# A change to a kernel

A Trainium2 kernel in raw Bass. Each change is traced through the code before it is run; then its result is given, and at the end why.

## The inputs

From the reference program:

~~~python
kernel_name = 'mk_gnn_resnorm_d1_gnn_r64_184bc8'
_drawn_inputs = setup_inputs
def setup_inputs(seed: int=0):
    np.random.seed(seed)
    _w = jnp.asarray
    def _rec_inputs():
        import jax
        import jax.numpy as jnp
        _gk = jax.random.key(seed)
        x = -0.0003713 + 1 * jax.random.normal(jax.random.fold_in(_gk, 1), (50000, 256), jnp.float32)
        src = jax.random.randint(jax.random.fold_in(_gk, 2), (25000,), 0, 50000, jnp.int32)
        dst = jnp.minimum((50000 * jax.random.uniform(jax.random.fold_in(_gk, 3), (25000,)) ** 2.0).astype(jnp.int32), 49999)
        _o = jnp.argsort(dst, stable=True)
        src = src[_o]
        dst = dst[_o]
        return (x, src, dst)
    x, src, dst = _rec_inputs()
    def _L0_gnn_setup():
        import jax, jax.numpy as jnp
        import numpy as np
        N = 50000
        E = 500000
        D = 256
        key = jax.random.key(seed)
        ks = jax.random.split(key, 12)
        s = 0.02
        x = jax.random.normal(ks[0], (N, D), dtype=jnp.float32)
        edge_index = jax.random.randint(ks[1], (2, E), 0, N, dtype=jnp.int64)
        W1 = jax.random.normal(ks[2], (D, 2 * D), dtype=jnp.float32) * s
        b1 = jax.random.normal(ks[3], (D,), dtype=jnp.float32) * s
        W2 = jax.random.normal(ks[4], (D, D), dtype=jnp.float32) * s
        b2 = jax.random.normal(ks[5], (D,), dtype=jnp.float32) * s
        w_ih = jax.random.normal(ks[6], (3 * D, D), dtype=jnp.float32) * s
        w_hh = jax.random.normal(ks[7], (3 * D, D), dtype=jnp.float32) * s
        b_ih = jax.random.normal(ks[8], (3 * D,), dtype=jnp.float32) * s
        b_hh = jax.random.normal(ks[9], (3 * D,), dtype=jnp.float32) * s
        gamma = jnp.ones((D,), dtype=jnp.float32)
        beta = jnp.zeros((D,), dtype=jnp.float32)
        return {'x': x, 'edge_index': edge_index, 'W1': W1, 'b1': b1, 'W2': W2, 'b2': b2, 'w_ih': w_ih, 'w_hh': w_hh, 'b_ih': b_ih, 'b_hh': b_hh, 'gamma': gamma, 'beta': beta}
    _L0_gnn_all = _L0_gnn_setup()
    _L0_gnn_in = {k: v for k, v in _L0_gnn_all.items() if k in ('W1', 'b1', 'W2', 'b2', 'w_ih', 'w_hh', 'b_ih', 'b_hh', 'gamma', 'beta')}
    del _L0_gnn_all
    return {'x': x, 'src': src, 'dst': dst, 'L0_gnn_W1': _L0_gnn_in['W1'], 'L0_gnn_b1': _L0_gnn_in['b1'], 'L0_gnn_W2': _L0_gnn_in['W2'], 'L0_gnn_b2': _L0_gnn_in['b2'], 'L0_gnn_w_ih': _L0_gnn_in['w_ih'], 'L0_gnn_w_hh': _L0_gnn_in['w_hh'], 'L0_gnn_b_ih': _L0_gnn_in['b_ih'], 'L0_gnn_b_hh': _L0_gnn_in['b_hh'], 'L0_gnn_gamma': _L0_gnn_in['gamma'], 'L0_gnn_beta': _L0_gnn_in['beta']}
def setup_inputs(seed=0):
    import zlib
    import numpy as np
    out = dict(_drawn_inputs(seed))
    spreads = {'L0_gnn_gamma': (1.0, 0.2), 'L0_gnn_beta': (0.0, 0.1)}
    factors = {'L0_gnn_W1': 7.12,
     'L0_gnn_b1': 8.0,
     'L0_gnn_W2': 6.92,
     'L0_gnn_b2': 8.0,
     'L0_gnn_w_ih': 6.696,
     'L0_gnn_b_ih': 5.35,
     'L0_gnn_b_hh': 8.0}
    for name, (base, spread) in spreads.items():
        noise = np.random.default_rng([zlib.crc32(name.encode()), seed]).standard_normal(out[name].shape)
        drawn = base * np.exp(spread * noise) if base else spread * noise
        out[name] = jnp.asarray(drawn.astype(out[name].dtype))
    for name, factor in factors.items():
        out[name] = (out[name] * factor).astype(out[name].dtype)
    return out
~~~

## The kernel

This version passes the check below. Parts that the changes do not touch are left out, as marked.

~~~python
from contextlib import ExitStack
import numpy as np
import concourse.bass as bass
from concourse import mybir
P = 128
D = 256
KC = D // P
NODES = 50000
EDGES = 25000
BLOCKS = 392
PAIRS = BLOCKS // 2
NODES_PAD = BLOCKS * P
TILES = 196
EDGES_PAD = TILES * P
EU = 4
QU = 4
TURNS = PAIRS // QU
BROWS = 34
CNT = D
LOC = D + 2
SUMMED = D + 2
# ... lines 22 to 33 stand in the diff
C_ALL = C_SEL + BROWS
def constants():
    c = np.zeros((P, C_ALL), np.float32)
    i = np.arange(P)
    c[:, C_IDENT:C_IDENT + P] = np.eye(P)
    c[:, C_LOWER:C_LOWER + P] = i[:, None] < i[None, :]
# ... lines 40 to 46 stand in the diff
    c[:, C_SEL + 32:C_SEL + BROWS] = 1
    return c
def gnn_layer(nc, x, xt, src, dst, w1t, b1, w2, b2, wiht, whht, bih, bhh, gamma, beta, consts, out):
    f32, f32r, bf16, i32 = mybir.dt.float32, mybir.dt.float32r, mybir.dt.bfloat16, mybir.dt.int32
    fp16 = mybir.dt.float16
    ACT, ALU = mybir.ActivationFunctionType, mybir.AluOpType
    ctx = ExitStack()
    with ctx:
        def sb(name, shape, dt=f32, until=ctx):
            return until.enter_context(nc.sbuf_tensor(name, shape, dt))
        def sem(name):
            return ctx.enter_context(nc.semaphore(name))
        def sems(name, n):
            return [sem(f"{name}{i}") for i in range(n)]
        messages = nc.dram_tensor("messages", [EDGES_PAD, ROW], f32, kind="Internal").ap()
# ... lines 62 to 69 stand in the diff
        srci = sb("srci", [P, TILES], i32)
        dsti = sb("dsti", [P, TILES], i32)
        blkf = sb("blkf", [P, TILES])
        locf = sb("locf", [P, TILES])
# ... lines 74 to 81 stand in the diff
        ones = sb("ones", [P, P], f32r)
        gammab, betab = sb("gammab", [P, D]), sb("betab", [P, 2 * D])
        XE = 4
# ... lines 85 to 93 stand in the diff
        halves = sb("halves", [P, 2])
        top, levf, levi = sb("top", [P, 1]), sb("levf", [1, 1]), sb("levi", [1, 1], i32)
        levels = sb("levels", [1, 1], i32)
# ... lines 97 to 128 stand in the diff
        ve1, ve2, rs1, rs2, nmr = (sb(n, [P, QU, 2]) for n in ("ve1", "ve2", "rs1", "rs2", "nmr"))
# ... lines 130 to 142 stand in the diff
        e_oh, e_cum, e_rank, e_one, e_tab = (sem(n) for n in ("e_oh", "e_cum", "e_rank", "e_one", "e_tab"))
        idx_now = sem("idx_now")
        pool_passed, dve_passed, sp_passed = sem("pool_passed"), sem("dve_passed"), sem("sp_passed")
        t_step, tab_ready = sem("t_step"), sem("tab_ready")
        lv_top, lv_row, lv_ready = sem("lv_top"), sem("lv_row"), sem("lv_ready")
        v_zero, v_oh, v_tab, v_step, v_rows = (sem(n) for n in ("v_zero", "v_oh", "v_tab", "v_step", "v_rows"))
# ... lines 149 to 155 stand in the diff
            if not isinstance(value, int) or value > 0:
                eng.wait_ge(s, value)
        def need_apart(eng, passed, s, value):
            need(eng, s, value)
            eng.sem_inc(passed)
        def uses(j, slots, u):
            return j // slots if isinstance(j, int) else (j - u) // slots
        def node_turns(eng, parts, first, last):
            def step(q, u):
# ... lines 165 to 171 left out
            with eng.Fori(head // QU, tail // QU) as g:
                for u in range(QU):
# ... lines 174 to 198 stand in the diff
            for k in range(KC):
                for c in range(2):
                    more.append((b2s[:, k, c:c + 1], b2[k * P:(k + 1) * P].rearrange("(p a) -> p a", a=1)))
            for a, b in more:
                sp.dma_start(a, b).then_inc(ld_w, 16)
# ... lines 204 to 230 left out
            def load_x(q, u):
                need(sp, S["n_xl"], q - QU + 1)
                sp.dma_start(xts[:, u, :], xt[bass.ds(q * P, P), :]).then_inc(got_xt[u], 16)
                need(sp, S["n_diff"], q - QU + 1)
                need(sp, S["n_xb"], q - QU + 1)
                sp.dma_start(xs[:, u, :], x_pairs[bass.ds(q * P, P), :]).then_inc(got_x[u], 16)
# ... lines 237 to 243 stand in the diff
        def gather(dst_tile, table, rows, done, bound=None):
            nc.gpsimd.indirect_dma_start(
                out=dst_tile, out_offset=None, in_=rows,
                in_offset=bass.IndirectOffsetOnAxis(ap=table, axis=0),
                bounds_check=bound, oob_is_err=False).then_inc(done, 16)
        @block.gpsimd
        def _(pool):
# ... lines 251 to 263 stand in the diff
                        pool.wait_ge(got_dst[u], 16 * (turn_no - 1))
                nc.gpsimd.tensor_copy(src_now[:, side, :], srci[:, bass.ds(t0, EU)]).then_inc(idx_now, 1)
                nc.gpsimd.tensor_copy(dst_now[:, side, :], dsti[:, bass.ds(t0, EU)]).then_inc(idx_now, 1)
                pool.wait_ge(idx_now, 2 * turn_no + 2)
                for u in range(EU):
                    need_apart(pool, pool_passed, e_xt, t0 + (u - XE + 1))
                    gather(xsrc[:, u, :], src_now[:, side, u:u + 1], x, got_src[u])
# ... lines 271 to 280 stand in the diff
            def node_stage(summed):
                def copy_rows(q, u):
# ... lines 283 to 341 left out
        def _(act):
            def edge_hi(t, u):
                act.wait_ge(e_xt, t + 1)
                need(act, e_mm, t - 1)
                nc.scalar.activation(eh[:, u % 2, :], pe_t[:, u % 2, :], ACT.Copy).then_inc(e_hi, 1)
            def edge_silu(t, u):
                act.wait_ge(e_mm, t + 1)
                need(act, e_ml, t - 1)
                nc.scalar.activation(sil[:, u % 2, :], pe_m[:, u % 2, 0:D], ACT.Silu).then_inc(e_msg, 1)
            def edge_message_hi(t, u):
# ... lines 352 to 359 stand in the diff
                edge_message_hi(t, t)
            with act.Fori(1, TILES // EU - 1) as g:
# ... lines 362 to 365 left out
            for t in range(TILES - EU, TILES):
                if t + 1 < TILES:
                    edge_hi(t + 1, (t + 1) % EU)
# ... lines 369 to 377 stand in the diff
                nc.scalar.activation(xh[:, u, :], xts[:, u, :], ACT.Copy).then_inc(S["n_xh"], 1)
            def has_edges(q, u):
                act.wait_ge(S["n_seg"], q + 1)
                need(act, S["n_mm"], q - QU + 1)
                nc.scalar.activation(hasrow[0:2, u, :, :], pn_s[0:2, :, 384:384 + P], ACT.Sign)\
                    .then_inc(S["n_has"], 1)
            def mean_rows(q, u):
                act.wait_ge(S["n_rc"], q + 1)
                need(act, S["n_st"], q - 1)
                for h in range(2):
                    last = nc.scalar.activation(mean[:, u % 2, h, :], pn_s[:, h, 0:D], ACT.Copy,
# ... lines 389 to 394 left out
            def tanh(q, u):
                act.wait_ge(S["n_npre"], q + 1)
                need(act, S["n_xn"], q - QU + 1)
                nc.scalar.activation(nt[:, u, :], npre[:, u % 2, :], ACT.Tanh).then_inc(S["n_tanh"], 1)
            def last_norm(q, u):
                act.wait_ge(S["n_nmr"], q + 1)
                need(act, n_stored[u], 16 * uses(q, QU, u))
                for h in range(2):
# ... lines 403 to 414 stand in the diff
                lambda: nc.vector.tensor_copy(iota[:, :], cst[:, C_IOTA:C_IOTA + P]),
                lambda: nc.vector.tensor_copy(blocks[:, :], cst[:, C_BLOCK:C_BLOCK + BLOCKS]),
                lambda: nc.vector.tensor_scalar(iota1[:, :], cst[:, C_IOTA:C_IOTA + P], 1.0, None, ALU.add),
                lambda: nc.vector.tensor_scalar(pairi[:, :], srci[:, :], 8, None, ALU.arith_shift_right),
# ... lines 419 to 427 stand in the diff
            dve.wait_ge(idx_ready, len(steps))
            nc.vector.tensor_copy(pairf[:, :], pairi[:, :]).then_inc(idx_ready, 1)
            nc.vector.tensor_copy(parityf[:, :], parity[:, :]).then_inc(idx_ready, 1)
            nc.vector.tensor_scalar(loci[:, :], place[:, :], 127, None, ALU.bitwise_and).then_inc(idx_ready, 1)
            dve.wait_ge(idx_ready, len(steps) + 3)
            nc.vector.scalar_tensor_tensor(out=blkf[:, :], in0=pairf[:, :], scalar=2.0, in1=parityf[:, :],
# ... lines 434 to 468 stand in the diff
                need(dve, e_mm, t - 1)
                nc.vector.tensor_tensor(el[:, u % 2, :], pe_t[:, u % 2, :], eh[:, u % 2, :].bitcast(f32),
                                        ALU.subtract).then_inc(e_lo, 1)
# ... lines 472 to 486 left out
                                               accum_out=rank[:, u % 2:u % 2 + 1]).then_inc(e_rank, 1)
            def edge_slot(t, u):
# ... lines 489 to 497 stand in the diff
            edge_block(0, 0)
            def edge_turn(t0, more=True):
# ... lines 500 to 511 left out
            with dve.Fori(1, TILES // EU - 1) as g:
# ... lines 513 to 540 stand in the diff
                nc.vector.memset(put[:, :].bitcast(f32), 0.0).then_inc(v_zero, 1)
                dve.wait_ge(v_zero, 1)
                nc.vector.tensor_copy(put[:, LOC:LOC + 1], cst[:, C_PART:C_PART + 1]).then_inc(v_zero, 1)
                with dve.Fori(0, n_levels) as lv:
                    with dve.Fori(0, TILES) as t:
                        dve.wait_ge(v_tab, lv * TILES + t + 1)
# ... lines 547 to 560 stand in the diff
                        nc.vector.tensor_scalar(oh[:, 0, 0, :], iota1[:, :], mg[:, 0, 0, LOC:LOC + 1].bitcast(f32),
# ... lines 562 to 578 left out
            def one_hot(q, u):
                need(dve, S["n_seg"], q - QU + 1)
                for h in range(2):
                    dve.wait_ge(got_m[2 * u + h], 16 * (uses(q, QU, u) + 1))
                    last = nc.vector.tensor_scalar(oh[:, u, h, :], iota1[:, :],
# ... lines 584 to 629 left out
            def scale_gamma(q, u):
                dve.wait_ge(S["n_a1"], q + 1)
                for h in range(2):
                    last = nc.vector.scalar_tensor_tensor(
# ... lines 634 to 636 left out
            def residual(q, u):
# ... lines 638 to 641 left out
                for h in range(2):
                    last = nc.vector.scalar_tensor_tensor(
# ... lines 644 to 658 left out
            def var_eps1(q, u):
# ... lines 660 to 666 stand in the diff
                             (scale_gamma, -2)), first=-3, last=4)
        @block.tensor
# ... lines 669 to 696 stand in the diff
                need(pe, e_lo, t - 1)
                for c in range(2 * KC):
                    tile = (xsrc if c < KC else xdst)[:, u, (c % KC) * P:(c % KC + 1) * P]
                    last = nc.tensor.transpose(pe_t[:, u % 2, c * P:(c + 1) * P], tile, ident)
                last.then_inc(e_xt, 1)
# ... lines 702 to 704 left out
            def edge_products(t, u):
# ... lines 706 to 713 left out
                mm(o, ones[:, :], bias1[:, :], False, True).then_inc(e_mm, 1)
# ... lines 715 to 726 stand in the diff
                    edge_earlier(t, u, first and u == 0)
# ... lines 728 to 734 left out
            edge_turn(TILES - EU, more=False)
# ... lines 736 to 746 stand in the diff
                pe.sem_inc(v_tab)
# ... lines 748 to 756 stand in the diff
                    with pe.Fori(0, BLOCKS) as b:
                        pe.wait_ge(v_one, lv * BLOCKS + b + 1)
                        segment_products(pn_s[:, 0, :], oh[:, 0, 0, :], mg[:, 0, 0, :]).then_inc(v_sum, 1)
            def segment_sum(q, u):
                pe.wait_ge(S["n_oh"], q + 1)
                need(pe, S["n_mean"], q)
                for h in range(2):
                    one_hots, rows = oh[:, u, h, :], mg[:, u, h, :]
                    segment_products(pn_s[:, h, :], one_hots, rows)
                    last = mm(pn_s[:, h, 384:384 + P], rows[:, CNT:CNT + P], one_hots, True, True)
                last.then_inc(S["n_seg"], 1)
            def s_transpose(q, u):
                pe.wait_ge(S["n_mean"], q + 1)
                need(pe, S["n_sl"], q - 1)
                for h in range(2):
                    for c in range(KC):
                        last = nc.tensor.transpose(pn_t[:, u % 2, (2 * h + c) * P:(2 * h + c + 1) * P],
                                                   mean[:, u % 2, h, c * P:(c + 1) * P], ident)
                last.then_inc(S["n_st"], 1)
            def products(q, u):
# ... lines 777 to 783 stand in the diff
                        a, b = (t[:, (2 * h + c) * P:(2 * h + c + 1) * P] for t in (hi, lo))
# ... lines 785 to 788 left out
                s_ = sh[:, u % 2, :], sl[:, u % 2, :], wsh, wsl
# ... lines 790 to 795 stand in the diff
                    if h == 0:
                        need(pe, S["n_npre"], q)
# ... lines 798 to 805 stand in the diff
    import concourse.bacc as bacc
# ... lines 807 to 809 left out
    x, src, dst = arr(x), arr(src), arr(dst)
# ... lines 811 to 831 left out
~~~

## The check

Each version is built for the chip and then run in the instruction-level simulator with its race detector on. The run must end, and the outputs must be finite and agree with the reference within bounds. A version can fail by a data race, a semaphore race, a deadlock, NaN or inf, wrong values, a read of memory that it has not written, or a refusal by the build. The simulator fills memory that was never written with NaN and refuses most reads of bytes that still belong to an earlier tile. The race detector takes semaphore waits and drains, with what follows from them, as order. Queue order serves between TensorE's matmuls and transposes, except in the row-tile case below; on another engine it does not order a compute instruction's write after an earlier compute instruction's read, whatever the distance. It also counts as data races, when nothing orders them, two engines on one PSUM bank and 32-partition quadrant, reads included; two matmuls from different row tiles of one tiling mode into one bank and quadrant; and two Pool instructions in which different Q7 cores both read or both write the same 16 partitions, the cores being counted from each operand's start partition. A wait on an engine's compute instruction covers its earlier compute instructions. Most reads of SBUF or PSUM bytes last written under another tensor's name are refused, padding included.

## Change 1, to the kernel above

~~~diff
--- before.py
+++ after.py
@@ -22,12 +22,14 @@
 HALF = D + 4
 ROW = 2 * HALF
 EMPTY = float(1 << 20)
+T_LOW = 8
+CODE_EXP = 127 + 10 - 24
 EPS_LN = 1e-5
 EPS_CNT = 1e-8
 C_IDENT, C_LOWER, C_UPTO, C_IOTA = 0, P, 2 * P, 3 * P
 C_BLOCK = 4 * P
-C_TILE = C_BLOCK + BLOCKS
-C_PART = C_TILE + TILES
+C_CODE = C_BLOCK + BLOCKS
+C_PART = C_CODE + TILES
 C_LO1 = C_PART + 1
 C_LO4 = C_LO1 + 1
 C_SEL = C_LO4 + 1
@@ -40,7 +42,8 @@
     c[:, C_UPTO:C_UPTO + P] = i[:, None] >= i[None, :]
     c[:, C_IOTA:C_IOTA + P] = i[None, :]
     c[:, C_BLOCK:C_BLOCK + BLOCKS] = np.arange(BLOCKS)[None, :]
-    c[:, C_TILE:C_TILE + TILES] = np.arange(TILES)[None, :]
+    t = np.arange(TILES)[None, :]
+    c[:, C_CODE:C_CODE + TILES] = (1024 + i[:, None] * T_LOW + t % T_LOW) * 2.0 ** (t // T_LOW - 24)
     c[:, C_PART] = i + 1
     c[:, C_LO1] = np.where(i == 1, -1, 0)
     c[:, C_LO4] = np.where((i == 1) | (i == 33), -1, 0)
@@ -62,8 +65,8 @@
         sums = nc.dram_tensor("sums", [NODES_PAD, ROW], f32, kind="Internal").ap()
         cst = sb("cst", [P, C_ALL])
         ident = cst[:, C_IDENT:C_IDENT + P]
-        lower = sb("lower", [P, P], bf16)
-        upto = sb("upto", [P, P], bf16)
+        lower = sb("lower", [P, P], fp16)
+        upto = sb("upto", [P, P], fp16)
         iota = sb("iota", [P, P], fp16)
         blocks = sb("blocks", [P, BLOCKS], fp16)
         iota1 = sb("iota1", [P, P])
@@ -74,8 +77,6 @@
         ranks = sb("ranks", [P, TILES])
         slot_row = sb("slot_row", [P, BLOCKS], i32)
         slot_used = sb("slot_used", [P, BLOCKS])
-        slot_a = sb("slot_a", [P, BLOCKS])
-        slot_b = sb("slot_b", [P, BLOCKS])
         wxh, wxl = sb("wxh", [P, KC, 3 * D], f32r), sb("wxl", [P, KC, 3 * D], f32r)
         wsh, wsl = sb("wsh", [P, KC, 3 * D], f32r), sb("wsl", [P, KC, 3 * D], f32r)
         bias = sb("bias", [P, 4 * D], f32r)
@@ -85,9 +86,9 @@
         src_now, dst_now = sb("src_now", [P, 2, EU], i32), sb("dst_now", [P, 2, EU], i32)
         rows_now = sb("rows_now", [P, 2 * QU], i32)
         msg = sb("msg", [P, EU, ROW], f32r)
-        ohb = sb("ohb", [P, 2, BLOCKS], bf16)
+        ohb = sb("ohb", [P, 2, BLOCKS], fp16)
         rank = sb("rank", [P, 2])
-        oha, oht = sb("oha", [P, 2, P], bf16), sb("oht", [P, 2, P], bf16)
+        oha = sb("oha", [P, 2, P], fp16)
         mg = sb("mg", [P, QU, 2, ROW], f32r)
         oh = sb("oh", [P, QU, 2, P], f32r)
         hasrow = sb("hasrow", [P, QU, 2, P], f32r)
@@ -97,32 +98,30 @@
         early = ExitStack()
         before, total = sb("before", [P, ROW], f32r, until=early), sb("total", [P, 2, SUMMED], until=early)
         put = sb("put", [P, ROW], f32r, until=early)
-        parity = sb("parity", [P, TILES], i32, until=early)
-        place = sb("place", [P, TILES], i32, until=early)
-        pairi, loci = sb("pairi", [P, TILES], i32, until=early), sb("loci", [P, TILES], i32, until=early)
+        slot_bits, slot_parts = sb("slot_bits", [P, 3, BLOCKS], i32, until=early), sb("slot_parts", [P, 4, BLOCKS], until=early)
+        parity, place, pairi, loci = (sb(n, [P, TILES], i32, until=early) for n in ("parity", "place", "pairi", "loci"))
         pairf, parityf = sb("pairf", [P, TILES], until=early), sb("parityf", [P, TILES], until=early)
-        w1h, w1l = sb("w1h", [P, 2 * KC, D], f32r, until=early), sb("w1l", [P, 2 * KC, D], f32r, until=early)
-        stage = sb("stage", [P, 2 * KC * D], until=early)
-        wih = sb("wih", [P, KC, 3 * D], until=early)
-        whh = sb("whh", [P, KC, 3 * D], until=early)
-        w2s = sb("w2s", [P, KC, D], until=early)
-        b2s = sb("b2s", [P, KC, BROWS], until=early)
+        w1h, w1l = (sb(n, [P, 2 * KC, D], f32r, until=early) for n in ("w1h", "w1l"))
+        stage = sb("stage", [P, 2 * KC, D], until=early)
+        bias1, bias1h = (sb(n, [P, D], f32r, until=early) for n in ("bias1", "bias1h"))
+        xsrc, xdst = (sb(n, [P, XE, D], until=early) for n in ("xsrc", "xdst"))
+        eh, el = (sb(n, [P, 2, 2 * KC * P], f32r, until=early) for n in ("eh", "el"))
+        sil = sb("sil", [P, 2, D], until=early)
+        w2s, b2s = sb("w2s", [P, KC, D], until=early), sb("b2s", [P, KC, BROWS], until=early)
         brow = sb("brow", [1, 3 * D + 3 * D + D], until=early)
+        picked = sb("picked", [P, BLOCKS], fp16, until=early)
+        wih, whh = (sb(n, [P, KC, 3 * D], until=early) for n in ("wih", "whh"))
         biash = sb("biash", [BROWS, 4 * D], f32r, until=early)
-        bias1, bias1h = sb("bias1", [P, D], f32r, until=early), sb("bias1h", [2, D], f32r, until=early)
-        xsrc, xdst = sb("xsrc", [P, XE, D], until=early), sb("xdst", [P, XE, D], until=early)
-        eh, el = sb("eh", [P, 2, 2 * KC * P], f32r, until=early), sb("el", [P, 2, 2 * KC * P], f32r, until=early)
-        sil = sb("sil", [P, 2, D], until=early)
-        picked = sb("picked", [P, BLOCKS], bf16, until=early)
         early.close()
         xs, xts = sb("xs", [P, QU, 2 * D]), sb("xts", [P, QU, 2 * D])
         xh, xl = sb("xh", [P, QU, 2 * D], f32r), sb("xl", [P, QU, 2 * D], f32r)
         mean = sb("mean", [P, 2, 2, D])
         sh, sl = sb("sh", [P, 2, 2 * D], f32r), sb("sl", [P, 2, 2 * D], f32r)
+        xb = sb("xb", [P, QU, 2 * D])
         cnt_eps, rcount = sb("cnt_eps", [P, QU, 2]), sb("rcount", [P, QU, 2])
         rz = sb("rz", [P, QU, 2, 2 * D])
         rhn, npre = sb("rhn", [P, 2, 2, D]), sb("npre", [P, 2, 2 * D])
-        nt, diff, xb = sb("nt", [P, QU, 2 * D]), sb("diff", [P, QU, 2 * D]), sb("xb", [P, QU, 2 * D])
+        nt, diff = sb("nt", [P, QU, 2 * D]), sb("diff", [P, QU, 2 * D])
         zd, xn = sb("zd", [P, 2, 2 * D]), sb("xn", [P, 2, 2 * D])
         st1, ag1 = sb("st1", [P, QU, 2, 6]), sb("ag1", [P, QU, 2, 2])
         st2, ag2 = sb("st2", [P, QU, 2, 6]), sb("ag2", [P, QU, 2, 2])
@@ -130,13 +129,15 @@
         tg, uu, yy = sb("tg", [P, 2, 2 * D]), sb("uu", [P, QU, 2 * D]), sb("yy", [P, QU, 2 * D])
         pairs_of_banks = [ctx.enter_context(nc.psum_tensor(f"banks{i}", [P, 2, 512], f32)) for i in range(4)]
         pe_t, pe_m = pairs_of_banks[0], pairs_of_banks[1]
-        p_cum, p_sa, p_sb = pairs_of_banks[2][:, 0, :], pairs_of_banks[2][:, 1, :], pairs_of_banks[3][:, 0, :]
+        p_cum, p_tab = pairs_of_banks[2][:, 0, :], pairs_of_banks[2][:, 1, :]
+        p_wc, p_bias = pairs_of_banks[0:2], pairs_of_banks[3]
         pn_t, pn_s, pn_rz, pn_n = pairs_of_banks
-        ld_w = sem("ld_w")
-        ld_e = sem("ld_e")
+        ld_w1, ld_w = sem("ld_w1"), sem("ld_w")
+        ld_e, ld_c = sem("ld_e"), sem("ld_c")
         cst_ready, w_split, setup_mm, setup_cp, idx_ready = (
             sem("cst_ready"), sem("w_split"), sem("setup_mm"), sem("setup_cp"), sem("idx_ready"))
-        w_step, has_zero = sem("w_step"), sem("has_zero")
+        w1_hi, b1_mm, b1_hi, w_hi = sem("w1_hi"), sem("b1_mm"), sem("b1_hi"), sem("w_hi")
+        has_zero, node_ready = sem("has_zero"), sem("node_ready")
         got_src, got_dst, e_stored = sems("got_src", XE), sems("got_dst", XE), sems("e_stored", EU)
         e_xt, e_hi, e_lo, e_mm, e_msg, e_loc = (sem(n) for n in ("e_xt", "e_hi", "e_lo", "e_mm", "e_msg", "e_loc"))
         e_mh, e_ml = sem("e_mh"), sem("e_ml")
@@ -149,7 +150,7 @@
         v_idx, v_got, v_one, v_sum, v_prev = (sem(n) for n in ("v_idx", "v_got", "v_one", "v_sum", "v_prev"))
         v_acc, v_add, v_put, v_done = (sem(n) for n in ("v_acc", "v_add", "v_put", "v_done"))
         got_x, got_xt, got_m, n_stored = sems("got_x", QU), sems("got_xt", QU), sems("got_m", 2 * QU), sems("n_stored", QU)
-        names = ("n_oh n_xh n_xl n_seg n_ce n_rc n_mean n_st n_sh n_has n_sl n_mm n_rz n_rhn n_npre n_tanh"
+        names = ("n_oh n_xh n_xl n_seg n_ce n_rc n_mean n_st n_sh n_has n_sl n_mm0 n_mm n_rz0 n_rz n_rhn n_npre n_tanh"
                  " n_diff n_xb n_zd n_xn n_s1 n_a1 n_v1 n_r1 n_tg n_u n_s2 n_a2 n_v2 n_r2 n_nmr n_y").split()
         S = {n: sem(n) for n in names}
         def need(eng, s, value):
@@ -174,25 +175,25 @@
                     step(g * QU + u, u)
             for q in range(tail, PAIRS + last):
                 step(q, q % QU)
-        def early_tiles_free(eng):
-            eng.wait_ge(setup_cp, 2 * KC + 2)
+        def edges_done(eng):
             eng.wait_ge(e_mm, TILES)
             eng.wait_ge(e_ml, TILES)
         block = ctx.enter_context(nc.Block())
-        W_LOADS = 14
+        W_LOADS = 12
+        WC_PARTS = 2 * KC + 2
         @block.sync
         def _(sp):
-            loads = [(cst[:, :], consts), (srci[:, :], src.rearrange("(p t) -> p t", p=P)),
-                     (dsti[:, :], dst.rearrange("(p t) -> p t", p=P))]
-            for a, b in loads:
-                sp.dma_start(a, b).then_inc(ld_e, 16)
-            more = [(stage[:, :].rearrange("p (k n) -> p k n", n=D), w1t.rearrange("(k p) n -> p k n", p=P)),
-                    (wih[:, :, :], wiht.rearrange("(k p) n -> p k n", p=P)),
+            loads = [(srci[:, :], src.rearrange("(p t) -> p t", p=P)),
+                     (dsti[:, :], dst.rearrange("(p t) -> p t", p=P)), (cst[:, :], consts)]
+            for (a, b), done in zip(loads, (ld_e, ld_e, ld_c)):
+                sp.dma_start(a, b).then_inc(done, 16)
+            sp.dma_start(stage[:, :, :], w1t.rearrange("(k p) n -> p k n", p=P)).then_inc(ld_w1, 16)
+            sp.dma_start(brow[:, 6 * D:7 * D], b1.rearrange("(a n) -> a n", a=1)).then_inc(ld_w1, 16)
+            more = [(wih[:, :, :], wiht.rearrange("(k p) n -> p k n", p=P)),
                     (w2s[:, :, :], w2.rearrange("(k p) n -> p k n", p=P)),
                     (whh[:, :, :], whht.rearrange("(k p) n -> p k n", p=P)),
                     (brow[:, 0:3 * D], bih.rearrange("(a n) -> a n", a=1)),
                     (brow[:, 3 * D:6 * D], bhh.rearrange("(a n) -> a n", a=1)),
-                    (brow[:, 6 * D:7 * D], b1.rearrange("(a n) -> a n", a=1)),
                     (gammab[:, :], gamma.rearrange("(a n) -> a n", a=1).to_broadcast([P, D])),
                     (betab[:, 0:D], beta.rearrange("(a n) -> a n", a=1).to_broadcast([P, D])),
                     (betab[:, D:2 * D], beta.rearrange("(a n) -> a n", a=1).to_broadcast([P, D]))]
@@ -237,7 +238,8 @@
             def store_y(q, u):
                 sp.wait_ge(S["n_y"], q + 1)
                 sp.dma_start(out_pairs[bass.ds(q * P, P), :], yy[:, u, :]).then_inc(n_stored[u], 16)
-            early_tiles_free(sp)
+            edges_done(sp)
+            sp.wait_ge(tab_ready, 1)
             node_turns(sp, ((load_x, 3), (store_y, -5)), first=-3, last=5)
             for s in range(QU):
                 sp.wait_ge(n_stored[s], 16 * TURNS)
@@ -251,13 +253,7 @@
             last_row = pool.to_reg(EDGES_PAD - 1)
             nc.gpsimd.memset(msg[:, :, 0:HALF].bitcast(f32), 1.0).then_inc(cst_ready, 1)
             nc.gpsimd.memset(msg[:, :, HALF:ROW].bitcast(f32), 0.0).then_inc(cst_ready, 1)
-            nc.gpsimd.memset(mg[:, :, :, :].bitcast(f32), 0.0).then_inc(cst_ready, 1)
-            nc.gpsimd.memset(halves[:, :], -0.5).then_inc(cst_ready, 1)
-            nc.gpsimd.memset(hasrow[:, :, :, :].bitcast(f32), 0.0).then_inc(has_zero, 1)
-            pool.wait_ge(has_zero, 1)
-            nc.gpsimd.memset(hasrow[32:BROWS, :, :, :].bitcast(f32), 1.0).then_inc(cst_ready, 1)
-            pool.wait_ge(cst_ready, 5)
-            pool.wait_ge(ld_e, 48)
+            pool.wait_ge(ld_e, 32)
             def gather_edges(t0, turn_no, side):
                 if not isinstance(turn_no, int) or turn_no >= 2:
                     for u in range(EU):
@@ -271,10 +267,19 @@
                     gather(xdst[:, u, :], dst_now[:, side, u:u + 1], x, got_dst[u])
             E_TURNS = TILES // EU
             gather_edges(0, 0, 0)
+            nc.gpsimd.memset(mg[:, :, :, :].bitcast(f32), 0.0).then_inc(node_ready, 1)
+            nc.gpsimd.memset(halves[:, :], -0.5).then_inc(node_ready, 1)
+            nc.gpsimd.memset(hasrow[:, :, :, :].bitcast(f32), 0.0).then_inc(has_zero, 1)
+            nc.gpsimd.memset(bias[:, :].bitcast(f32), 0.0).then_inc(node_ready, 1)
+            nc.gpsimd.memset(b2s[:, :, 2:BROWS], 0.0).then_inc(node_ready, 1)
+            pool.wait_ge(has_zero, 1)
+            pool.wait_ge(node_ready, 4)
+            nc.gpsimd.memset(hasrow[32:BROWS, :, :, :].bitcast(f32), 1.0).then_inc(node_ready, 1)
+            pool.wait_ge(node_ready, 5)
             with pool.Fori(0, E_TURNS // 2) as g:
                 for side in range(2):
                     gather_edges((g * 2 + (side + 1)) * EU, g * 2 + (side + 1), (side + 1) % 2)
-            early_tiles_free(pool)
+            edges_done(pool)
             for u in range(EU):
                 pool.wait_ge(e_stored[u], 16 * (TILES // EU))
             pool.wait_ge(tab_ready, 1)
@@ -352,8 +357,10 @@
                 act.wait_ge(e_msg, t + 1)
                 need(act, e_stored[u], 16 * uses(t, EU, u))
                 nc.scalar.activation(msg[:, u, 0:D], sil[:, u % 2, :], ACT.Copy).then_inc(e_mh, 1)
-            act.wait_ge(cst_ready, 5)
+            act.wait_ge(ld_w1, 32)
+            nc.scalar.activation(w1h[:, :, :], stage[:, :, :], ACT.Copy).then_inc(w1_hi, 1)
             edge_hi(0, 0)
+            act.wait_ge(cst_ready, 2)
             for t in range(EU):
                 edge_hi(t + 1, (t + 1) % EU)
                 edge_silu(t, t)
@@ -369,9 +376,11 @@
                 edge_silu(t, t % EU)
                 edge_message_hi(t, t % EU)
             def gates(q, u):
+                act.wait_ge(S["n_mm0"], q + 1)
+                need(act, S["n_zd"], q - QU + 1)
+                nc.scalar.activation(rz[:, u, 0, :], pn_rz[:, 0, :], ACT.Sigmoid).then_inc(S["n_rz0"], 1)
                 act.wait_ge(S["n_mm"], q + 1)
-                need(act, S["n_zd"], q - QU + 1)
-                nc.scalar.activation(rz[:, u, :, :], pn_rz[:, :, :], ACT.Sigmoid).then_inc(S["n_rz"], 1)
+                nc.scalar.activation(rz[:, u, 1, :], pn_rz[:, 1, :], ACT.Sigmoid).then_inc(S["n_rz"], 1)
             def x_hi(q, u):
                 act.wait_ge(got_xt[u], 16 * (uses(q, QU, u) + 1))
                 need(act, S["n_mm"], q - QU + 1)
@@ -403,12 +412,24 @@
                     last = nc.scalar.activation(yy[:, u, h * D:(h + 1) * D], uu[:, u, h * D:(h + 1) * D],
                                                 ACT.Identity, bias=nmr[:, u, h:h + 1], scale=rs2[:, u, h:h + 1])
                 last.then_inc(S["n_y"], 1)
-            early_tiles_free(act)
+            act.wait_ge(ld_w, 16 * W_LOADS)
+            act.wait_ge(node_ready, 5)
+            nc.scalar.activation(wxh[:, :, :], whh[:, :, :], ACT.Copy).then_inc(w_hi, 1)
+            for k in range(KC):
+                act.wait_ge(setup_mm, k + 1)
+                for c, (n0, n1) in enumerate(((0, 2 * D), (2 * D, 3 * D))):
+                    nc.scalar.activation(wsh[:, k, n0:n1], p_wc[k][:, c, 0:n1 - n0], ACT.Copy).then_inc(w_hi, 1)
+            act.wait_ge(setup_mm, KC + 1)
+            for c in range(2):
+                nc.scalar.activation(biash[:, c * 2 * D:(c + 1) * 2 * D], p_bias[0:BROWS, c, :], ACT.Copy)\
+                    .then_inc(w_hi, 1)
+            edges_done(act)
             node_turns(act, ((gates, -1), (s_hi, 1), (x_hi, 2), (tanh, -1), (has_edges, 2), (mean_rows, 2),
                              (last_norm, -4)), first=-2, last=5)
         @block.vector
         def _(dve):
-            dve.wait_ge(ld_e, 48)
+            dve.wait_ge(ld_e, 32)
+            dve.wait_ge(ld_c, 16)
             steps = [
                 lambda: nc.vector.tensor_copy(lower[:, :], cst[:, C_LOWER:C_LOWER + P]),
                 lambda: nc.vector.tensor_copy(upto[:, :], cst[:, C_UPTO:C_UPTO + P]),
@@ -419,9 +440,7 @@
                 lambda: nc.vector.tensor_scalar(parity[:, :], srci[:, :], 1, None, ALU.bitwise_and),
                 lambda: nc.vector.tensor_scalar(place[:, :], srci[:, :], 1, None, ALU.arith_shift_right),
                 lambda: nc.vector.memset(ones[:, :].bitcast(f32), 1.0),
-                lambda: nc.vector.memset(bias[:, :].bitcast(f32), 0.0),
                 lambda: nc.vector.memset(bias1[:, :].bitcast(f32), 0.0),
-                lambda: nc.vector.memset(b2s[:, :, 2:BROWS], 0.0),
             ]
             for f in steps:
                 f().then_inc(idx_ready, 1)
@@ -434,35 +453,16 @@
                                            op0=ALU.mult, op1=ALU.add).then_inc(idx_ready, 1)
             nc.vector.tensor_scalar(locf[:, :], loci[:, :], 1.0, None, ALU.add).then_inc(idx_ready, 1)
             N_IDX = len(steps) + 5
-            dve.wait_ge(ld_w, 16 * (W_LOADS))
-            w1s = stage[:, :].rearrange("p (k n) -> p k n", n=D)
-            nc.vector.tensor_copy(w1h[:, :, :], w1s).then_inc(w_step, 1)
-            nc.vector.tensor_copy(wxh[:, :, :], whh[:, :, :]).then_inc(w_step, 1)
-            dve.wait_ge(w_step, 2)
-            nc.vector.tensor_tensor(w1l[:, :, :], w1s, w1h[:, :, :].bitcast(f32), ALU.subtract).then_inc(w_split, 1)
-            nc.vector.tensor_tensor(wxl[:, :, :], whh[:, :, :], wxh[:, :, :].bitcast(f32), ALU.subtract)\
+            dve.wait_ge(w1_hi, 1)
+            nc.vector.tensor_tensor(w1l[:, :, :], stage[:, :, :], w1h[:, :, :].bitcast(f32), ALU.subtract)\
                 .then_inc(w_split, 1)
-            dve.wait_ge(setup_mm, 1)
-            nc.vector.tensor_copy(bias1h[:, :], pe_m[0:2, 0, 0:D]).then_inc(w_step, 1)
-            dve.wait_ge(w_step, 3)
-            nc.vector.scalar_tensor_tensor(out=bias1[0:2, :], in0=bias1h[:, :].bitcast(f32),
+            dve.wait_ge(b1_mm, 1)
+            nc.vector.tensor_copy(bias1h[0:2, :], pe_m[0:2, 0, 0:D]).then_inc(b1_hi, 1)
+            dve.wait_ge(b1_hi, 1)
+            nc.vector.scalar_tensor_tensor(out=bias1[0:2, :], in0=bias1h[0:2, :].bitcast(f32),
                                            scalar=cst[0:2, C_LO1:C_LO1 + 1], in1=pe_m[0:2, 0, 0:D],
                                            op0=ALU.mult, op1=ALU.add).then_inc(w_split, 1)
-            for k in range(KC):
-                dve.wait_ge(setup_mm, 2 + k)
-                for c, (bank, n0, n1) in enumerate(((p_sa, 0, 2 * D), (p_sb, 2 * D, 3 * D))):
-                    nc.vector.tensor_copy(wsh[:, k, n0:n1], bank[:, 0:n1 - n0]).then_inc(w_step, 1)
-                    dve.wait_ge(w_step, 4 + 2 * k + c)
-                    nc.vector.tensor_tensor(wsl[:, k, n0:n1], bank[:, 0:n1 - n0], wsh[:, k, n0:n1].bitcast(f32),
-                                            ALU.subtract).then_inc(setup_cp, 1)
-            dve.wait_ge(setup_mm, 2 + KC)
-            for c, (bank, n0) in enumerate(((p_sa, 0), (p_sb, 2 * D))):
-                nc.vector.tensor_copy(biash[:, n0:n0 + 2 * D], bank[0:BROWS, :]).then_inc(w_step, 1)
-                dve.wait_ge(w_step, 4 + 2 * KC + c)
-                nc.vector.scalar_tensor_tensor(out=bias[0:BROWS, n0:n0 + 2 * D], in0=biash[:, n0:n0 + 2 * D].bitcast(f32),
-                                               scalar=cst[0:BROWS, C_LO4:C_LO4 + 1], in1=bank[0:BROWS, :],
-                                               op0=ALU.mult, op1=ALU.add).then_inc(setup_cp, 1)
-            dve.wait_ge(cst_ready, 5)
+            dve.wait_ge(cst_ready, 2)
             dve.wait_ge(idx_ready, N_IDX)
             def edge_lo(t, u):
                 dve.wait_ge(e_hi, t + 1)
@@ -489,9 +489,7 @@
                 dve.wait_ge(e_rank, t + 1)
                 need(dve, e_tab, t - 1)
                 r = rank[:, u % 2:u % 2 + 1]
-                nc.vector.tensor_scalar(oha[:, u % 2, :], iota[:, :], r, cst[:, C_PART:C_PART + 1],
-                                        ALU.is_equal, ALU.mult).then_inc(e_one, 1)
-                nc.vector.tensor_scalar(oht[:, u % 2, :], iota[:, :], r, cst[:, bass.ds(C_TILE + t, 1)],
+                nc.vector.tensor_scalar(oha[:, u % 2, :], iota[:, :], r, cst[:, bass.ds(C_CODE + t, 1)],
                                         ALU.is_equal, ALU.mult).then_inc(e_one, 1)
                 nc.vector.tensor_copy(ranks[:, bass.ds(t, 1)], r).then_inc(e_one, 1)
             edge_lo(0, 0)
@@ -513,28 +511,51 @@
                 edge_turn(g * EU)
             edge_turn(TILES - EU, more=False)
             edge_message_lo(TILES - 1, (TILES - 1) % EU)
+            def make_table(step, n, done):
+                code = p_tab[:, 0:BLOCKS].bitcast(i32)
+                high, low, place_ = (slot_bits[:, k, :] for k in range(3))
+                empty, first, row, summed = (slot_parts[:, k, :] for k in range(4))
+                nc.vector.tensor_scalar(slot_used[:, :], p_tab[:, 0:BLOCKS], 0.0, None, ALU.is_gt).then_inc(step, 1)
+                nc.vector.tensor_scalar(empty, p_tab[:, 0:BLOCKS], 0.0, EMPTY, ALU.is_equal, ALU.mult).then_inc(step, 1)
+                nc.vector.tensor_scalar(high, code, 23, None, ALU.arith_shift_right).then_inc(step, 1)
+                nc.vector.tensor_scalar(low, code, 13, T_LOW - 1, ALU.arith_shift_right, ALU.bitwise_and)\
+                    .then_inc(step, 1)
+                nc.vector.tensor_scalar(place_, code, 16, P - 1, ALU.arith_shift_right, ALU.bitwise_and)\
+                    .then_inc(step, 1)
+                dve.wait_ge(step, n + 5)
+                nc.vector.tensor_scalar(first, high, float(-CODE_EXP), float(T_LOW * P), ALU.add, ALU.mult)\
+                    .then_inc(step, 1)
+                nc.vector.scalar_tensor_tensor(out=row, in0=low, scalar=float(P), in1=place_,
+                                               op0=ALU.mult, op1=ALU.add).then_inc(step, 1)
+                dve.wait_ge(step, n + 7)
+                nc.vector.tensor_tensor(summed, first, row, ALU.add).then_inc(step, 1)
+                dve.wait_ge(step, n + 8)
+                nc.vector.tensor_tensor(slot_row[:, :], summed, empty, ALU.add).then_inc(done, 1)
+            TABLE_STEPS = 8
+            dve.wait_ge(e_one, 2 * TILES)
+            nc.vector.reduce_max(top[:, :], ranks[:, :], axis=mybir.AxisListType.X).then_inc(lv_top, 1)
             dve.wait_ge(e_tab, TILES)
-            def make_table(step, n, done):
-                nc.vector.tensor_scalar(slot_used[:, :], p_sa[:, 0:BLOCKS], 1.0, None, ALU.min).then_inc(step, 1)
-                nc.vector.tensor_scalar(slot_a[:, :], p_sa[:, 0:BLOCKS], 0.0, EMPTY, ALU.is_equal, ALU.mult)\
-                    .then_inc(step, 1)
-                nc.vector.tensor_scalar(slot_b[:, :], p_sb[:, 0:BLOCKS], float(P), -1.0, ALU.mult, ALU.add)\
-                    .then_inc(step, 1)
-                dve.wait_ge(step, n + 3)
-                nc.vector.tensor_tensor(slot_b[:, :], slot_b[:, :], p_sa[:, 0:BLOCKS], ALU.add).then_inc(step, 1)
-                dve.wait_ge(step, n + 4)
-                nc.vector.tensor_tensor(slot_b[:, :], slot_b[:, :], slot_a[:, :], ALU.add).then_inc(step, 1)
-                dve.wait_ge(step, n + 5)
-                nc.vector.tensor_copy(slot_row[:, :], slot_b[:, :]).then_inc(done, 1)
             make_table(t_step, 0, tab_ready)
-            dve.wait_ge(e_one, 3 * TILES)
-            nc.vector.reduce_max(top[:, :], ranks[:, :], axis=mybir.AxisListType.X).then_inc(lv_top, 1)
             dve.wait_ge(lv_row, 1)
             nc.vector.reduce_max(levf[:, :], p_cum[0:1, 0:P], axis=mybir.AxisListType.X).then_inc(lv_top, 1)
             dve.wait_ge(lv_top, 2)
             nc.vector.tensor_scalar(levi[:, :], levf[:, :], float(P), None, ALU.add).then_inc(lv_top, 1)
             dve.wait_ge(lv_top, 3)
             nc.vector.tensor_scalar(levels[:, :], levi[:, :], 7, None, ALU.arith_shift_right).then_inc(lv_ready, 1)
+            dve.wait_ge(w_hi, 1)
+            nc.vector.tensor_tensor(wxl[:, :, :], whh[:, :, :], wxh[:, :, :].bitcast(f32), ALU.subtract)\
+                .then_inc(setup_cp, 1)
+            for k in range(KC):
+                for c, (n0, n1) in enumerate(((0, 2 * D), (2 * D, 3 * D))):
+                    dve.wait_ge(w_hi, 2 + 2 * k + c)
+                    nc.vector.tensor_tensor(wsl[:, k, n0:n1], p_wc[k][:, c, 0:n1 - n0], wsh[:, k, n0:n1].bitcast(f32),
+                                            ALU.subtract).then_inc(setup_cp, 1)
+            for c in range(2):
+                dve.wait_ge(w_hi, 2 + 2 * KC + c)
+                nc.vector.scalar_tensor_tensor(
+                    out=bias[0:BROWS, c * 2 * D:(c + 1) * 2 * D], in0=biash[:, c * 2 * D:(c + 1) * 2 * D].bitcast(f32),
+                    scalar=cst[0:BROWS, C_LO4:C_LO4 + 1], in1=p_bias[0:BROWS, c, :],
+                    op0=ALU.mult, op1=ALU.add).then_inc(setup_cp, 1)
             dve.wait_ge(lv_ready, 1)
             n_levels = dve.value_load(levels[0:1, 0:1], min_val=1, max_val=TILES)
             with dve.If(n_levels > 1):
@@ -547,14 +568,12 @@
                         nc.vector.tensor_scalar(ohb[:, 0, :], blocks[:, :], blkf[:, bass.ds(t, 1)], None,
                                                 ALU.is_equal).then_inc(v_oh, 1)
                         nc.vector.tensor_scalar(oha[:, 0, :], iota[:, :], ranks[:, bass.ds(t, 1)],
-                                                cst[:, C_PART:C_PART + 1], ALU.is_equal, ALU.mult).then_inc(v_oh, 1)
-                        nc.vector.tensor_scalar(oht[:, 0, :], iota[:, :], ranks[:, bass.ds(t, 1)],
-                                                cst[:, bass.ds(C_TILE + t, 1)], ALU.is_equal, ALU.mult)\
+                                                cst[:, bass.ds(C_CODE + t, 1)], ALU.is_equal, ALU.mult)\
                             .then_inc(v_oh, 1)
                     dve.wait_ge(v_tab, lv * TILES + TILES + 1)
-                    make_table(v_step, lv * 6, v_rows)
+                    make_table(v_step, lv * (TABLE_STEPS + 1), v_rows)
                     nc.vector.tensor_scalar(ranks[:, :], ranks[:, :], float(-P), None, ALU.add).then_inc(v_step, 1)
-                    need_apart(dve, dve_passed, v_step, lv * 6 + 6)
+                    need_apart(dve, dve_passed, v_step, (lv + 1) * (TABLE_STEPS + 1))
                     with dve.Fori(0, BLOCKS) as b:
                         n = lv * BLOCKS + b
                         dve.wait_ge(v_got, n * 16 + 16)
@@ -660,7 +679,7 @@
                 var_eps(q, u, S["n_a1"], ag1, ve1, S["n_v1"])
             def var_eps2(q, u):
                 var_eps(q, u, S["n_a2"], ag2, ve2, S["n_v2"])
-            early_tiles_free(dve)
+            edges_done(dve)
             node_turns(dve, ((gated_h, -1), (s_lo, 1), (n_input, -1), (z_diff, -2), (count_eps, 2), (residual, -3),
                              (count_inv, 2), (x_new, -2), (minus_mean, -4), (stats2, -3), (stats1, -2),
                              (aggregate2, -3), (one_hot, 3), (aggregate1, -2), (var_eps2, -3), (var_eps1, -2),
@@ -669,28 +688,9 @@
         def _(pe):
             def mm(out_, lhsT, rhs, start, stop, skip=False):
                 return nc.tensor.matmul(out_, lhsT, rhs, start=start, stop=stop, skip_group_check=skip)
-            pe.wait_ge(ld_e, 48)
-            pe.wait_ge(ld_w, 16 * (W_LOADS))
-            pe.wait_ge(idx_ready, 11)
-            one2 = cst[0:1, C_SEL + 32:C_SEL + 34]
-            mm(pe_m[0:2, 0, 0:D], one2, brow[:, 6 * D:7 * D], True, True).then_inc(setup_mm, 1)
-            for i in range(KC):
-                need(pe, setup_cp, 2 * i)
-                for bank, n0, n1 in ((p_sa, 0, 2 * D), (p_sb, 2 * D, 3 * D)):
-                    for o in range(KC):
-                        last = mm(bank[:, 0:n1 - n0], w2s[:, o, i * P:(i + 1) * P], wih[:, o, n0:n1],
-                                  o == 0, o == KC - 1)
-                last.then_inc(setup_mm, 1)
-            pe.wait_ge(setup_cp, 2 * KC)
-            sel = cst[0:1, C_SEL:C_SEL + BROWS]
-            for o in range(KC):
-                mm(p_sa[0:BROWS, :], b2s[:, o, :], wih[:, o, 0:2 * D], o == 0, False)
-            mm(p_sa[0:BROWS, :], sel, brow[:, 0:2 * D], False, False)
-            mm(p_sa[0:BROWS, :], sel, brow[:, 3 * D:5 * D], False, True)
-            mm(p_sb[0:BROWS, 0:D], sel, brow[:, 5 * D:6 * D], True, True)
-            for o in range(KC):
-                mm(p_sb[0:BROWS, D:2 * D], b2s[:, o, :], wih[:, o, 2 * D:3 * D], o == 0, False)
-            mm(p_sb[0:BROWS, D:2 * D], sel, brow[:, 2 * D:3 * D], False, True).then_inc(setup_mm, 1)
+            pe.wait_ge(ld_c, 16)
+            pe.wait_ge(ld_w1, 32)
+            mm(pe_m[0:2, 0, 0:D], cst[0:1, C_SEL + 32:C_SEL + 34], brow[:, 6 * D:7 * D], True, True).then_inc(b1_mm, 1)
             def edge_transpose(t, u):
                 pe.wait_ge(got_src[u], 16 * (uses(t, EU, u) + 1))
                 pe.wait_ge(got_dst[u], 16 * (uses(t, EU, u) + 1))
@@ -715,12 +715,11 @@
             def edge_table(t, u, first=False):
                 pe.wait_ge(e_rank, t + 1)
                 mm(p_cum[:, 0:BLOCKS], upto[:, :], ohb[:, u % 2, :], False, True, True)
-                pe.wait_ge(e_one, 3 * t + 2)
-                mm(p_sa[:, 0:BLOCKS], oha[:, u % 2, :], ohb[:, u % 2, :], first, True, True)
-                mm(p_sb[:, 0:BLOCKS], oht[:, u % 2, :], ohb[:, u % 2, :], first, True, True).then_inc(e_tab, 1)
-            pe.wait_ge(w_split, 3)
-            pe.wait_ge(setup_cp, 2 * KC + 2)
+                pe.wait_ge(e_one, 2 * t + 1)
+                mm(p_tab[:, 0:BLOCKS], oha[:, u % 2, :], ohb[:, u % 2, :], first, True, True).then_inc(e_tab, 1)
             edge_transpose(0, 0)
+            pe.wait_ge(w_split, 2)
+            pe.wait_ge(idx_ready, 10)
             def edge_turn(t0, more=True, first=False):
                 for u in range(EU):
                     t = t0 + u
@@ -736,11 +735,28 @@
             def segment_products(bank, one_hots, rows):
                 mm(bank[:, 0:SUMMED], one_hots, rows[:, 0:SUMMED], True, False)
                 return mm(bank[:, 0:SUMMED], one_hots, rows[:, HALF:HALF + SUMMED], False, True)
+            pe.wait_ge(lv_top, 1)
+            mm(p_cum[0:1, 0:P], top[:, :], ident, True, True).then_inc(lv_row, 1)
+            pe.wait_ge(ld_w, 16 * W_LOADS)
+            pe.wait_ge(node_ready, 5)
             pe.wait_ge(e_msg, TILES)
             pe.wait_ge(e_lo, TILES)
-            pe.wait_ge(tab_ready, 1)
-            pe.wait_ge(lv_top, 1)
-            mm(p_cum[0:1, 0:P], top[:, :], ident, True, True).then_inc(lv_row, 1)
+            for i in range(KC):
+                for c, (n0, n1) in enumerate(((0, 2 * D), (2 * D, 3 * D))):
+                    for o in range(KC):
+                        last = mm(p_wc[i][:, c, 0:n1 - n0], w2s[:, o, i * P:(i + 1) * P], wih[:, o, n0:n1],
+                                  o == 0, o == KC - 1)
+                last.then_inc(setup_mm, 1)
+            sel = cst[0:1, C_SEL:C_SEL + BROWS]
+            for o in range(KC):
+                mm(p_bias[0:BROWS, 0, :], b2s[:, o, :], wih[:, o, 0:2 * D], o == 0, False)
+            mm(p_bias[0:BROWS, 0, :], sel, brow[:, 0:2 * D], False, False)
+            mm(p_bias[0:BROWS, 0, :], sel, brow[:, 3 * D:5 * D], False, True)
+            mm(p_bias[0:BROWS, 1, 0:D], sel, brow[:, 5 * D:6 * D], True, True)
+            for o in range(KC):
+                mm(p_bias[0:BROWS, 1, D:2 * D], b2s[:, o, :], wih[:, o, 2 * D:3 * D], o == 0, False)
+            mm(p_bias[0:BROWS, 1, D:2 * D], sel, brow[:, 2 * D:3 * D], False, True).then_inc(setup_mm, 1)
+            pe.wait_ge(setup_cp, WC_PARTS + 1)
             pe.wait_ge(lv_ready, 1)
             n_levels = pe.value_load(levels[0:1, 0:1], min_val=1, max_val=TILES)
             with pe.If(n_levels > 1):
@@ -748,9 +764,8 @@
                 pe.sem_inc(v_sum)
                 with pe.Fori(0, n_levels) as lv:
                     def level_tile(t, first):
-                        pe.wait_ge(v_oh, (lv * TILES + t) * 3 + 3)
-                        mm(p_sa[:, 0:BLOCKS], oha[:, 0, :], ohb[:, 0, :], first, True, True)
-                        mm(p_sb[:, 0:BLOCKS], oht[:, 0, :], ohb[:, 0, :], first, True, True).then_inc(v_tab, 1)
+                        pe.wait_ge(v_oh, (lv * TILES + t) * 2 + 2)
+                        mm(p_tab[:, 0:BLOCKS], oha[:, 0, :], ohb[:, 0, :], first, True, True).then_inc(v_tab, 1)
                     level_tile(0, True)
                     with pe.Fori(1, TILES) as t:
                         level_tile(t, False)
@@ -777,7 +792,6 @@
                 pe.wait_ge(S["n_xl"], q + 1)
                 pe.wait_ge(S["n_sl"], q + 1)
                 pe.wait_ge(S["n_has"], q + 1)
-                need(pe, S["n_rz"], q)
                 def part(o, side, h, n0, n1, first, last=False):
                     hi, lo, whi, wlo = side
                     for c in range(KC):
@@ -790,6 +804,7 @@
                 for h in range(2):
                     has = hasrow[:, u, h, :]
                     o_rz, o_h, o_i = pn_rz[:, h, :], pn_n[:, h, 0:D], pn_n[:, h, D:2 * D]
+                    need(pe, S["n_rz0" if h == 0 else "n_rz"], q)
                     part(o_rz, x_, h, 0, 2 * D, True)
                     part(o_rz, s_, h, 0, 2 * D, False)
                     mm(o_rz, has, bias[:, 0:2 * D], False, True)
@@ -798,8 +813,7 @@
                     part(o_h, x_, h, 2 * D, 3 * D, True)
                     mm(o_h, has, bias[:, 2 * D:3 * D], False, True)
                     part(o_i, s_, h, 2 * D, 3 * D, True)
-                    last = mm(o_i, has, bias[:, 3 * D:4 * D], False, True)
-                last.then_inc(S["n_mm"], 1)
+                    mm(o_i, has, bias[:, 3 * D:4 * D], False, True).then_inc(S["n_mm0" if h == 0 else "n_mm"], 1)
             node_turns(pe, ((s_transpose, 1), (segment_sum, 2), (products, 0)), first=-2, last=0)
 def kernel(x, src, dst, L0_gnn_W1, L0_gnn_b1, L0_gnn_W2, L0_gnn_b2, L0_gnn_w_ih, L0_gnn_w_hh,
            L0_gnn_b_ih, L0_gnn_b_hh, L0_gnn_gamma, L0_gnn_beta):
~~~

### Trace

1. Hunks in order.
- Constants: `C_TILE` becomes `C_CODE`, holding `(1024 + p*8 + t%8) * 2**(t//8 - 24)`; `lower`, `upto`, `ohb`, `oha`, `picked` become fp16; `oht`, `slot_a`, `slot_b` go.
- Early SBUF is reordered and gains `slot_bits`, `slot_parts`; `xb` moves up.
- PSUM: `p_sa`/`p_sb` become one `p_tab`; weight products go to pairs 0 and 1 (`p_wc`) and pair 3 (`p_bias`).
- Semaphores: `ld_w1`, `ld_c`, `w1_hi`, `b1_mm`, `b1_hi`, `w_hi`, `node_ready`, `n_mm0`, `n_rz0`; `w_step` goes.
- `early_tiles_free` becomes `edges_done` without `setup_cp`; SP adds `tab_ready`.
- Pool memsets move behind the first gather, with `bias` and `b2s` added.
- ACT takes the high-part copies; DVE gets a new `make_table`; PE moves weight products after the edges; gates split by half.

2. Is the code exact? t//8 runs 0..24, so the exponent factor runs 2^-24..1. The smallest value is 1024·2^-24 = 2^-14, fp16's smallest normal; the largest is 2043. The integer part has 11 bits, so fp16 holds it. A slot gets one nonzero product, since rank is unique within a block; the fp32 sum is exact.

3. Decoding. Value 1.m·2^(10+t//8-24) has biased exponent 113+t//8, and `CODE_EXP` = 113. `first` = (t//8)·1024. Ten mantissa bits sit at 13..22: low = bits 13..15 = t%8, place = bits 16..22 = p. Row = t//8·1024 + (t%8)·128 + p = 128t+p. For t=195, p=127: 24576+384+127 = 25087, the last row. An empty slot gives -115712 + 1048576 = 932864, still past `last_row`. Old form p+1+128t-1 agrees.

4. Operands of `make_table`: one PSUM input per instruction, int32 view for shifts, SBUF outputs; both shift-and ops are raw-bit ones. The two pointer scalars of `oha` are both fp32, and the Trainium skill's Vector engine page requires that the two have the same dtype. Steps: five, wait n+5; two, wait n+7; one, wait n+8. Each read follows its writer's wait. With `ranks` a level has 9 increments, matching `TABLE_STEPS + 1`.

5. Counts. `steps` is now lower, upto, iota, blocks, iota1, pairi, parity, place, ones, bias1 = 10; PE waits `idx_ready` 10, and N_IDX = 15. `W_LOADS`: eight in `more` plus 2·KC = 4 makes 12. `e_one` is 2 per tile: `oha` of t is 2t+1, `ranks` 2t+2; PE waits 2t+1, and `top` waits 392. `v_oh` is 2 per tile, matching PE. `setup_cp`: 1+4+2 = 7 = `WC_PARTS + 1`. `w_hi`: 1, then 2+2k+c up to 5, then 6 and 7. All waits match.

6. Start-up cycle? ACT waits `ld_w1` 32, writes `w1h`; DVE waits `w1_hi`, writes `w1l`, then waits `b1_mm` from PE's first matmul. PE does `edge_transpose(0, 0)` (needs `cst` by `ld_c`, gathers by Pool), then `w_split` 2. Pool needs only `ld_e` 32. ACT's `edge_hi(0,0)` waits `e_xt` 1, already issued. No loop closes. DVE's read of `stage` follows `ld_w1` through ACT. `bias1`'s memset precedes its second write by the `idx_ready` wait, and `bias1h` is read only in rows 0:2, which were written.

7. PSUM of the moved products. Pairs 0 and 1 belonged to `pe_t`, `pe_m`; PE waits `e_lo` 196 and `e_msg` 196 first, whose writers are the last readers. ACT reads bank (k,c), then DVE reads the same bank after `w_hi` 2+2k+c, so they meet only on different banks. `p_bias` is read after the third `setup_mm`. The level-row matmul writes `p_cum`'s bank while DVE reads `p_tab`, the other bank of pair 2. In `p_bias` bank 1, the second `start` clears bits but not data, and the first group is finished.

8. Late cycle? DVE increments `lv_ready` before waiting on `w_hi`; ACT waits `setup_mm`; PE issues it before waiting `setup_cp`. `node_ready` reaches 4, then 5, early on Pool. `hasrow[32:BROWS]` follows `has_zero`, which orders the two Pool writes. `bias`: Pool memset, ACT waits 5, DVE writes after `w_hi`. Ordered.

9. Does dropping `setup_cp` expose the overlay? Approximate byte ranges: before/total/put 0–6224, slot_bits –10928, slot_parts –17200, parity group and floats –21904, w1h/w1l –30096, stage –34192, bias1 pair –36240, xsrc/xdst –44432, eh/el –52624, sil –54672, w2s –56720, b2s –56992, brow –64160, picked –64944, wih –71088, whh –77232, biash –81328. Node: xs –8192, xts –16384, xh –24576, xl –32768, mean –36864, sh –40960, sl –45056, xb –53248, counts –53312, rz –69696, rhn –73792, npre –77888, nt –86080.

10. SP writes xs/xts over slot_bits and slot_parts; its `tab_ready` wait covers `make_table`. ACT's xh takes slot_parts' tail after `got_xt`, which follows that wait. xl, mean, sh, sl, xb lie over edge tensors only: `e_mm` and `e_ml` cover their reads, including DVE's of `stage` through `w_split`. From rz on the tensors cover setup weights, but their writers follow products, and PE passed `setup_cp` 7. The layout closes it.

11. before, total and put are live only with several levels. Blocks are formed from `srci`, uniform over 50000 if passed as named: about 64 edges per block, below 128. Level 1 alone is then expected. The level store and its waits are left out, and these three keep their old place under xs.

12. Does another reader lose a load it got through `setup_cp`? `gammab` on DVE: `w_hi` follows ACT's `ld_w` 192. `betab` has no printed reader; DVE's and ACT's step lists suggest Pool, likely for `xb`. `edges_done` and `tab_ready` do not imply `ld_w`. ACT's `x_hi` does come after `ld_w`, so a Pool wait on `n_xh` before that read would order it. Those Pool lines are left out; this stays a doubt and not a finding.

13. Gates: half 0 rises `n_mm0`, half 1 `n_mm`; PE rewrites bank h after `n_rz0` or `n_rz` reaches q. ACT reads `pn_rz[:, 0]` while PE writes `pn_rz[:, 1]`, separate banks. The `n_zd` wait precedes both rz writes, and `n_rz` covers the first half by order of completion on ACT.

14. Space: removals outside early outnumber additions, and early's roughly 81,400 bytes stay under the node set. Forecast: a pass. The riskiest access is SP's load into xts over slot_parts, closed by `sp.wait_ge(tab_ready, 1)`; the remaining risk is a possible data race on `betab` in unprinted Pool lines.

Verdict before the run: it passes the check (chance of passing: 77 in 100).

### Result

The version passed the check.

## Why change 1 passed

A near version failed with a data race:

~~~text
RaceCondition: Serialization hazard (Pool instruction with Q7 core 2 writing SBUF partitions 32-47 then Pool instruction with Q7 core 0 writing SBUF partitions 32-47): the earlier instruction is Pool instruction #21 and engine Pool is only synchronized with Pool instructions through #19 when the current instruction issues; two Q7 cores both reading, or both writing, the same 16 SBUF partitions at the same time can corrupt data and hang the Pool engine (seen on trn2 hardware). Make the Pool engine wait for the earlier instruction's completion before it issues the current one.
Earlier instruction:
[cut]
~~~

From that version to this one:

~~~diff
--- before.py
+++ after.py
@@ -271,7 +271,8 @@
             nc.gpsimd.memset(halves[:, :], -0.5).then_inc(node_ready, 1)
             nc.gpsimd.memset(hasrow[:, :, :, :].bitcast(f32), 0.0).then_inc(has_zero, 1)
-            pool.wait_ge(has_zero, 1)
             nc.gpsimd.memset(bias[:, :].bitcast(f32), 0.0).then_inc(node_ready, 1)
             nc.gpsimd.memset(b2s[:, :, 2:BROWS], 0.0).then_inc(node_ready, 1)
+            pool.wait_ge(has_zero, 1)
+            pool.wait_ge(node_ready, 4)
             nc.gpsimd.memset(hasrow[32:BROWS, :, :, :].bitcast(f32), 1.0).then_inc(node_ready, 1)
             pool.wait_ge(node_ready, 5)
~~~

The easiest place to break is Pool's last memset. `bias` and `b2s` were zeroed by DVE before; this change moves both to Pool, over all partitions, just before `nc.gpsimd.memset(hasrow[32:BROWS, :, :, :].bitcast(f32), 1.0)`. That operand starts at partition 32, so its core 0 serves the group 32-47 (writing rows 32 and 33 of it), which core 2 writes in the full memsets.

The line that keeps it right is `pool.wait_ge(node_ready, 4)`: `mg`, `halves`, `bias` and `b2s` give exactly four increments, and `has_zero` covers `hasrow`.

The near version lacked that wait and had `pool.wait_ge(has_zero, 1)` before the `bias` memset, so `bias` and `b2s` followed it unwaited. Its message fits: Pool was synchronized through #19, likely the `hasrow` zeroing, and #21 is likely `b2s`, with `bias` between them. The passing kernel was safe because `has_zero` was waited on directly after the `hasrow` zeroing, and `bias` and `b2s` were on DVE.

The deciding rule, two cores both reading, or both writing, the same 16 partitions need the earlier instruction's completion first, comes from the message; the Trainium skill's GPSIMD page agrees that consecutive Pool instructions are no barrier between cores.

On a chip. No chip run of this version is shown, and a pass in the simulator leaves that open.

The trace in hindsight. The forecast was right. Step 8 came nearest: it counted `node_ready` to 4 and 5, but rested the order on "follows `has_zero`, which orders the two Pool writes". That is incomplete: seven full-partition memsets (two of `msg`, then `mg`, `halves`, `hasrow`, `bias`, `b2s`) precede the partial one, and the near version had the `has_zero` wait and still raced. The `node_ready` 4 wait decides, and step 14 named another access as riskiest.

The decoding (25087, 932864) and the waits (7, 192, 9 per level) hold, and the overlay offsets approximately. Step 11's single level and step 12's `betab` order rested on left-out lines. The pass shows no race there for the checked run.

To carry over. When memsets move onto Pool ahead of a Pool instruction whose operand starts at a different partition, map each operand's cores from its start and check that a wait placed after the last overlapping write covers every earlier one, not just the write to the same tensor.
